# Linear-attention layer, then softmax-attention layer with tree-routed feed-forward, over eight sequences

A Trainium2 kernel in raw Bass, and a series of changes to it. Each change is traced through the code, then its result is given.

The kernel runs two phases one after the other, each with its own instruction stream per engine. The first loops over two groups of four sequences and eight chunks of 128 tokens, and writes `x_mid`; the second loops over the eight sequences, reads `x_mid` and writes `out`. TensorE fills eight PSUM banks that `Groups` deals out in a fixed order, and ScalarE and VectorE drain them. One `filled` and one `drained` semaphore per bank count fills and, outside the set-up groups, drains across both phases, and `Groups.filled`, `Groups.free` and `Groups.drained` turn a group's name and the loop index into thresholds. VectorE orders its own dependent steps by `dve_step`, which `settle()` waits on, and further semaphores order the DMA transfers and the SBUF buffers between engines.

## The inputs

The reference program's inputs, by name, type and shape:

~~~text
L0_attn_x: float32 [8, 1024, 128]
L0_attn_ln1_g: float32 [128]
L0_attn_ln1_b: float32 [128]
L0_attn_Wq: float32 [128, 1024]
L0_attn_Wk: float32 [128, 1024]
L0_attn_Wv: float32 [128, 1024]
L0_attn_Wo: float32 [1024, 128]
L0_attn_ln2_g: float32 [128]
L0_attn_ln2_b: float32 [128]
L0_attn_Wf1: float32 [128, 512]
L0_attn_Wf2: float32 [512, 128]
L0_ffn_ln1_g: float32 [128]
L0_ffn_ln1_b: float32 [128]
L0_ffn_w1: float32 [512, 128]
L0_ffn_b1: float32 [512]
L0_ffn_ln2_g: float32 [512]
L0_ffn_ln2_b: float32 [512]
L0_ffn_w2: float32 [128, 512]
L0_ffn_b2: float32 [128]
L1_attn_norm_w: float32 [128]
L1_attn_Wq: float32 [128, 128]
L1_attn_Wk: float32 [128, 64]
L1_attn_Wv: float32 [128, 64]
L1_attn_Wo: float32 [128, 128]
L1_attn_gate: float32 []
L1_attn_log_temperature: float32 []
L1_ffn_q_node_w: float32 [15, 128]
L1_ffn_q_node_b: float32 [15]
L1_ffn_q_w1: float32 [16, 128, 64]
L1_ffn_q_b1: float32 [16, 64]
L1_ffn_q_w2: float32 [16, 64, 128]
L1_ffn_q_b2: float32 [16, 128]
L1_ffn_k_node_w: float32 [15, 128]
L1_ffn_k_node_b: float32 [15]
L1_ffn_k_w1: float32 [16, 128, 64]
L1_ffn_k_b1: float32 [16, 64]
L1_ffn_k_w2: float32 [16, 64, 128]
L1_ffn_k_b2: float32 [16, 128]
L1_ffn_v_node_w: float32 [15, 128]
L1_ffn_v_node_b: float32 [15]
L1_ffn_v_w1: float32 [16, 128, 64]
L1_ffn_v_b1: float32 [16, 64]
L1_ffn_v_w2: float32 [16, 64, 128]
L1_ffn_v_b2: float32 [16, 128]
~~~

## The kernel

This version passes the check below. Parts that the changes do not touch are left out, as marked.

~~~python
from contextlib import ExitStack
import numpy as np
import concourse.bass as bass
from concourse import mybir
F32 = mybir.dt.float32
F32R = mybir.dt.float32r
BF16 = mybir.dt.bfloat16
I32 = mybir.dt.int32
ALU = mybir.AluOpType
ACT = mybir.ActivationFunctionType
AX = mybir.AxisListType
P = 128
NBANK = 8
class Groups:
    def __init__(self, names, before, undrained=(0,) * NBANK, held=(), held_banks=()):
        self.undrained = undrained
        self.slot, count = {}, [0] * NBANK
        rings = {False: [k for k in range(NBANK) if k not in held_banks], True: list(held_banks)}
        turn = {False: 0, True: 0}
        for name in names:
            own = name[0] in held
            k = rings[own][turn[own] % len(rings[own])]
            turn[own] += 1
            self.slot[name] = (k, count[k])
            count[k] += 1
        self.before, self.per = list(before), count
    def after(self, rounds):
        return [b + rounds * p for b, p in zip(self.before, self.per)]
    def filled(self, name, i):
        k, u = self.slot[name]
        return i * self.per[k] + (self.before[k] + u + 1)
    def free(self, name, i):
        k, u = self.slot[name]
        return i * self.per[k] + (self.before[k] - self.undrained[k] + u)
    def drained(self, name, i):
        return self.free(name, i) + 1
def build(nc, t):
    NB, T, D = t["L0_attn_x"].shape
    H, DH = 16, 64
    HF = t["L0_attn_Wf1"].shape[1]
    NS = 4
    NC = T // P
    NG = NB // NS
    NM = H * DH // P
    NF = HF // P
    W = 96
    ROUND = 12582912.0
    ctx = ExitStack()
    sb = lambda name, shape, dt=F32: ctx.enter_context(nc.sbuf_tensor(name, shape, dt))
    sem = lambda name: ctx.enter_context(nc.semaphore(name))
    with ctx:
        bank = [ctx.enter_context(nc.psum_tensor(f"bank{k}", [P, 512], F32)) for k in range(NBANK)]
        filled = [sem(f"filled{k}") for k in range(NBANK)]
        drained = [sem(f"drained{k}") for k in range(NBANK)]
        ident = sb("ident", [P, P])
        x_mid = t["x_mid"]
        const_loaded = sem("const_loaded")
        setup = Groups([("wsum", 0), ("wsum", 1)] + [("wT", j, h) for j in range(2) for h in range(1)],
                       [0] * NBANK)
        order_a = [("x1T",)]
        order_a += [("q", m) for m in range(NM)] + [("k", m) for m in range(NM)]
        order_a += [("v", s, h) for s in range(NS) for h in range(2)]
        order_a += [("kt", s, h) for s in range(NS) for h in range(2)]
        NQ = H // 4
        steps = []
        for n in range(NS * NQ + 4):
            if n < NS * NQ:
                steps.append(("sc", n))
            if 0 <= n - 2 < NS * NQ:
                steps.append(("av", n - 2))
                if (n - 2) % NQ == NQ - 1:
                    steps += [("st", (n - 2) // NQ, r) for r in range(3)]
            if 0 <= n - 4 and (n - 4) % 2 == 1:
                steps.append(("tr", (n - 4) // 2))
        order_a += steps
        order_a += [("wo",), ("x2T",)] + [("f1", m) for m in range(NF)] + [("f2",), ("x3T",)]
        order_a += [("w1", s) for s in range(NS)] + [("hT", m) for m in range(NF)] + [("w2",)]
        ga = Groups(order_a, setup.after(1), setup.after(1))
        phase_a(nc, t, ctx, bank, filled, drained, setup, ga, steps, ident)
        phase_b(nc, t, ctx, bank, filled, drained, ga, NG * NC, ident)
def phase_a(nc, t, ctx, bank, filled, drained, setup, ga, steps, ident):
    NB, T, D = t["L0_attn_x"].shape
    H, DH, NS, W = 16, 64, 4, 96
    HF = t["L0_attn_Wf1"].shape[1]
    NC, NG, NM, NF, NQ = T // P, NB // NS, H * DH // P, HF // P, H // 4
    ROUND = 12582912.0
    PAIRS = [(0, 3), (3, 6), (6, 8)]
    with ExitStack() as stack:
        sb = lambda name, shape, dt=F32: stack.enter_context(nc.sbuf_tensor(name, shape, dt))
        sem = lambda name: ctx.enter_context(nc.semaphore(name))
# ... lines 91 to 109 left out
        QT = sb("QT", [P, NM, NS * P])
        KBD = sb("KBD", [P, NM, 2, NS * P])
        Ktok = sb("Ktok", [P, NS, H, DH])
        V = sb("V", [P, NS, H, W])
        S = sb("S", [P, NS, NM, 2, W])
        PT = sb("PT", [P, 4, 4, P])
        AO = sb("AO", [P, 2, H * DH])
        rden = sb("rden", [P, 2, 4])
        GT = sb("GT", [P, NF, NS * P])
        hb = sb("hb", [P, NS, HF])
        pad = sb("pad", [P, 1])
        bst = sb("bst", [P, NS, 6])
        mv = sb("mv", [P, NS, 2])
        rs = sb("rs", [P, 4, 32])
        w1raw, w2raw = hb[:, 0, :], hb[:, 1, :]
        wabs = rs[:, 3, 0:4]
        x_loaded, x_used = sem("x_loaded"), sem("x_used")
        xn_ready = sem("xn_ready")
# ... lines 128 to 140 left out
        ITER = NG * NC
        block = stack.enter_context(nc.Block())
        def tile_of(ap, g, c):
            return ap.rearrange("b (c p) d -> p b c d", p=P)[:, bass.ds(g * NS, NS), bass.ds(c, 1), :] \
                .rearrange("p b c d -> p (b c) d")
        @block.sync
        def _(sp):
            for dst, src in ((w1raw.rearrange("p (m d) -> p m d", m=NF), t["L0_ffn_w1"].rearrange("(m p) d -> p m d", p=P)),
                             (w2raw, t["L0_ffn_w2"]), (ident[:, :], t["c_ident"]), (mask[:, :], t["c_mask"])):
                sp.dma_start(dst, src).then_inc(w_loaded, 16)
            for n, name in enumerate(("L0_attn_ln1_g", "L0_attn_ln1_b", "L0_attn_ln2_g", "L0_attn_ln2_b", "L0_ffn_ln1_g", "L0_ffn_ln1_b")):
                sp.dma_start(lng[:, n:n + 1], t[name].rearrange("(p a) -> p a", a=1)).then_inc(w2_loaded, 16)
            for n, name in enumerate(("L0_ffn_ln2_g", "L0_ffn_ln2_b")):
                for m in range(NF):
                    sp.dma_start(hln[:, n, m:m + 1], t[name][m * P:(m + 1) * P].rearrange("(p a) -> p a", a=1)).then_inc(w2_loaded, 16)
            for n, name in enumerate(("L0_attn_Wq", "L0_attn_Wk", "L0_attn_Wv")):
                sp.dma_start(wqkv[:, n, :], t[name]).then_inc(w2_loaded, 16)
            sp.dma_start(wo[:, :, :], t["L0_attn_Wo"].rearrange("(m p) d -> p m d", p=P)).then_inc(w2_loaded, 16)
            sp.dma_start(wf1[:, :], t["L0_attn_Wf1"]).then_inc(w2_loaded, 16)
            sp.dma_start(wf2[:, :, :], t["L0_attn_Wf2"].rearrange("(m p) d -> p m d", p=P)).then_inc(w2_loaded, 16)
            sp.dma_start(b1r[:, :], t["L0_ffn_b1"].rearrange("(a n) -> a n", a=1).broadcast_to([P, HF])).then_inc(w2_loaded, 16)
            sp.dma_start(b2r[:, :], t["L0_ffn_b2"].rearrange("(a n) -> a n", a=1).broadcast_to([P, D])).then_inc(w2_loaded, 16)
            with sp.Fori(0, NG) as g:
                with sp.Fori(0, NC) as c:
                    i = g * NC + c
                    sp.wait_ge(x_used, i)
                    sp.dma_start(xs[:, :, :], tile_of(t["L0_attn_x"], g, c)).then_inc(x_loaded, 16)
        W2_DMAS = 6 + 2 * NF + 3 + 3 + 2
        @block.gpsimd
        def _(pool):
            pool.memset(ones[:, :], 1.0).then_inc(zeroed, 1)
            pool.memset(KBD[:, :, :, :], 0.0).then_inc(zeroed, 1)
            pool.memset(S[:, :, :, :, :], 0.0).then_inc(zeroed, 1)
            pool.memset(V[:, :, :, DH + 1:W], 0.0).then_inc(zeroed, 1)
            pool.memset(V[:, :, :, DH:DH + 1], 1.0).then_inc(zeroed, 1)
            with pool.Fori(0, NG) as g:
                with pool.Fori(0, NC) as c:
                    i = g * NC + c
                    pool.wait_ge(xo_ready, i + 1)
                    pool.dma_start(tile_of(t["x_mid"], g, c), xo[:, :, :]).then_inc(xo_stored, 16)
            pool.wait_ge(xo_stored, 16 * ITER)
        @block.scalar
        def _(act):
            act.wait_ge(w_loaded, 64)
            act.activation(tmp[:, 0, :], w1raw, ACT.Abs, accum_out=wabs[:, 0:1]).then_inc(wabs_ready, 1)
            act.activation(tmp[:, 1, :], w2raw, ACT.Abs, accum_out=wabs[:, 1:2]).then_inc(wabs_ready, 1)
            act.wait_ge(w2_loaded, 16 * W2_DMAS)
            def full(name, i):
                act.wait_ge(filled[ga.slot[name][0]], ga.filled(name, i))
                return bank[ga.slot[name][0]]
            with act.Fori(0, NG) as g:
                with act.Fori(0, NC) as c:
                    i = g * NC + c
                    def drain(name, out, in_, func, **kw):
                        return act.activation(out, in_, func, **kw)
                    def affineT(name, n, k):
                        ps = full(name, i)
                        act.activation(hT[:, :], ps[:, :], ACT.Identity, scale=lng[:, 2 * n:2 * n + 1],
                                       bias=lng[:, 2 * n + 1:2 * n + 2]).then_inc(drained[ga.slot[name][0]], 1)
                    affineT(("x1T",), 0, 0)
                    for n in range(2 * NM):
                        act.wait_ge(tmin_ready, i * (2 * NM) + (n + 1))
                        act.activation(tmp[:, n % 4, :], tmp[:, n % 4, :], ACT.Exp).then_inc(texp_ready, 1)
                    for s in range(NS):
                        for h in range(2):
                            ps = full(("v", s, h), i)
                            act.activation(V[:, s, 8 * h:8 * h + 8, 0:DH], ps[:, :].rearrange("p (h d) -> p h d", d=DH),
                                           ACT.Copy).then_inc(drained[ga.slot[("v", s, h)][0]], 1)
                    for s in range(NS):
                        for h in range(2):
                            ps = full(("kt", s, h), i)
                            act.activation(Ktok[:, s, 8 * h:8 * h + 8, :], ps[:, :].rearrange("p (m d) -> p m d", d=DH),
                                           ACT.Copy).then_inc(drained[ga.slot[("kt", s, h)][0]], 1)
                    for step in steps:
                        if step[0] == "tr":
                            s, half = step[1] // 2, step[1] % 2
                            ps = full(step, i)
                            act.activation(QT[:, 4 * half:4 * half + 4, s * P:(s + 1) * P],
                                           ps[:, :].rearrange("p (m q) -> p m q", q=P),
                                           ACT.Copy).then_inc(drained[ga.slot[step][0]], 1)
                    affineT(("x2T",), 1, 1)
                    for m in range(NF):
                        ps = full(("f1", m), i)
                        act.activation(GT[:, m, :], ps[:, :], ACT.Gelu).then_inc(drained[ga.slot[("f1", m)][0]], 1)
                    affineT(("x3T",), 2, 2)
                    for s in range(NS):
                        act.wait_ge(drained[ga.slot[("w1", s)][0]], ga.drained(("w1", s), i))
                        act.activation(hb[:, s, :], hb[:, s, :], ACT.Gelu).then_inc(hact_ready, 1)
                    for m in range(NF):
                        ps = full(("hT", m), i)
                        act.activation(GT[:, m, :], ps[:, :], ACT.Identity, scale=hln[:, 0, m:m + 1],
                                       bias=hln[:, 1, m:m + 1]).then_inc(drained[ga.slot[("hT", m)][0]], 1)
        LN = 2 * NS + 12 + NS - 1
        DVE_ITER = 6 * LN + 1 + 2 * NS * NQ + 1
        @block.vector
        def _(dve):
            count = [0]
            base = [0]
            def step(ins):
                count[0] += 1
                ins.then_inc(dve_step, 1)
            def settle():
                dve.wait_ge(dve_step, base[0] + count[0])
            def do(ins):
                step(ins)
                settle()
            def rsqrt(x, n):
                y, u, v = rs[:, 0, 0:n], rs[:, 1, 0:n], rs[:, 2, 0:n]
                do(dve.tensor_scalar(u.bitcast(I32), x.bitcast(I32), 1, None, ALU.logical_shift_right))
                do(dve.tensor_scalar(y.bitcast(I32), u.bitcast(I32), -1.0, float(0x5F3759DF), ALU.mult, ALU.add))
                for _ in range(3):
                    do(dve.tensor_tensor(u, y, y, ALU.mult))
                    do(dve.scalar_tensor_tensor(u, u, -0.5, x, ALU.mult, ALU.mult))
                    do(dve.scalar_tensor_tensor(y, u, 1.5, y, ALU.add, ALU.mult))
                return y
            def layernorm(src, dst, ready):
                for s in range(NS):
                    step(dve.bn_stats(bst[:, s, :], src[:, s, :]))
                settle()
                dve.memset(pad[:, :], 0.0)
                for s in range(NS):
                    step(dve.bn_aggr(mv[:, s, :], bst[:, s, :]))
                settle()
                do(dve.tensor_scalar(rs[:, 3, 0:NS], mv[:, :, 1], 1e-5, None, ALU.add))
                y = rsqrt(rs[:, 3, 0:NS], NS)
                for s in range(NS):
                    ins = dve.tensor_scalar(dst[:, s, :], src[:, s, :], mv[:, s, 0:1], y[:, s:s + 1], ALU.subtract, ALU.mult)
                    if s < NS - 1 or ready is None:
                        step(ins)
                    else:
                        ins.then_inc(ready, 1)
            dve.wait_ge(w_loaded, 64)
            for j, wraw in enumerate((w1raw, w2raw)):
# ... lines 274 to 285 left out
                do(dve.tensor_tensor(q, q, wraw, ALU.subtract))
                dve.tensor_tensor(q, wraw, q, ALU.add).then_inc(wq_ready, 1)
                k = setup.slot[("wT", j, 0)][0]
                dve.wait_ge(filled[k], setup.filled(("wT", j, 0), 0))
                dst = w1T[:, :] if j == 0 else w2T[:, :, :].rearrange("p m d -> p (m d)")
                dve.tensor_copy(dst, bank[k][:, :]).then_inc(wT_ready, 1)
            dve.wait_ge(wT_ready, 2)
            dve.wait_ge(zeroed, 5)
            setup_steps = count[0]
            with dve.Fori(0, NG) as g:
                dve.memset(S[0:DH, :, :, 0, 0:DH + 1], 0.0).then_inc(state_ready, 1)
                dve.memset(S[DH:P, :, :, 1, 0:DH + 1], 0.0).then_inc(state_ready, 1)
                dve.wait_ge(state_ready, g * 2 + 2)
                dve.memset(pad[:, :], 0.0)
                with dve.Fori(0, NC) as c:
                    i = g * NC + c
                    base[0], count[0] = i * DVE_ITER + setup_steps, 0
                    def full(name):
                        dve.wait_ge(filled[ga.slot[name][0]], ga.filled(name, i))
                        return bank[ga.slot[name][0]]
                    def written(name):
                        dve.wait_ge(drained[ga.slot[name][0]], ga.drained(name, i))
                    def freed(name, ins):
                        ins.then_inc(drained[ga.slot[name][0]], 1)
                    dve.wait_ge(x_loaded, i * 16 + 16)
                    layernorm(xs, xn, xn_ready)
                    blocks = [("q", m) for m in range(NM)] + [("k", m) for m in range(NM)]
                    def phi(n):
                        name = blocks[n]
                        ps, m = bank[ga.slot[name][0]], name[1]
                        dve.wait_ge(texp_ready, i * (2 * NM) + (n + 1))
                        e = tmp[:, n % 4, :]
                        if name[0] == "q":
                            ins = dve.scalar_tensor_tensor(QT[:, m, :], ps[:, :], 1.0, e, ALU.add, ALU.max)
                        else:
                            dve.scalar_tensor_tensor(KBD[0:DH, m, 0, :], ps[0:DH, :], 1.0, e[0:DH, :], ALU.add, ALU.max)
                            ins = dve.scalar_tensor_tensor(KBD[DH:P, m, 1, :], ps[DH:P, :], 1.0, e[DH:P, :], ALU.add, ALU.max)
                        freed(name, ins)
# ... lines 324 to 355 left out
                    dve.tensor_tensor(x1[:, :, :], xs[:, :, :], ps[:, :].rearrange("p (s d) -> p s d", d=D), ALU.add)\
                       .then_inc(drained[ga.slot[("wo",)][0]], 1)
                    dve.wait_ge(drained[ga.slot[("wo",)][0]], ga.drained(("wo",), i))
                    layernorm(x1, xn, xn_ready)
                    ps = full(("f2",))
                    freed(("f2",), dve.tensor_tensor(x1[:, :, :], x1[:, :, :], ps[:, :].rearrange("p (s d) -> p s d", d=D), ALU.add))
                    dve.wait_ge(drained[ga.slot[("f2",)][0]], ga.drained(("f2",), i))
                    dve.tensor_tensor(x1[:, :, :], xs[:, :, :], x1[:, :, :], ALU.add).then_inc(x_used, 1)
                    dve.wait_ge(x_used, i + 1)
                    layernorm(x1, xa, None)
                    settle()
                    layernorm(xa, xn, xn_ready)
                    for s in range(NS):
                        ps = full(("w1", s))
                        freed(("w1", s), dve.tensor_tensor(hb[:, s, :], ps[:, :], b1r[:, :], ALU.add))
                        dve.wait_ge(drained[ga.slot[("w1", s)][0]], ga.drained(("w1", s), i))
                    dve.wait_ge(hact_ready, i * NS + NS)
                    layernorm(hb, hb, hn_ready)
                    ps = full(("w2",))
                    freed(("w2",), dve.tensor_tensor(x1[:, :, :], ps[:, :].rearrange("p (s d) -> p s d", d=D),
                                                     b2r[:, :].unsqueeze(1).broadcast_to([P, NS, D]), ALU.add))
                    dve.wait_ge(drained[ga.slot[("w2",)][0]], ga.drained(("w2",), i))
                    do(dve.tensor_tensor(x1[:, :, :], xa[:, :, :], x1[:, :, :], ALU.add))
                    dve.wait_ge(xo_stored, i * 16)
                    layernorm(x1, xo, xo_ready)
                    dve.wait_ge(xo_ready, i + 1)
                    assert count[0] == DVE_ITER, count[0]
        @block.tensor
        def _(pe):
            pe.wait_ge(zeroed, 5)
            pe.wait_ge(w_loaded, 64)
            pe.wait_ge(wabs_ready, 2)
# ... lines 388 to 398 left out
            with pe.Fori(0, NG) as g:
                with pe.Fori(0, NC) as c:
                    i = g * NC + c
                    def take(name):
                        k = ga.slot[name][0]
                        pe.wait_ge(drained[k], ga.free(name, i))
                        return bank[k]
                    def fill(name, ins):
                        ins.then_inc(filled[ga.slot[name][0]], 1)
                    def transposes(name, k):
                        pe.wait_ge(xn_ready, i * 3 + k)
                        ps = take(name)
                        for s in range(NS):
                            ins = pe.transpose(ps[:, s * P:(s + 1) * P], xn[:, s, :], ident[:, :])
                        fill(name, ins)
                    def drained_now(name):
                        k = ga.slot[name][0]
                        pe.wait_ge(drained[k], ga.drained(name, i))
                    transposes(("x1T",), 1)
                    drained_now(("x1T",))
# ... lines 419 to 424 left out
                            ps = take(("v", s, h))
                            fill(("v", s, h), pe.matmul(ps[:, :], hT[:, s * P:(s + 1) * P], wqkv[:, 2, h * 512:(h + 1) * 512], start=True, stop=True))
                    drained_now(("k", NM - 1))
                    drained_now(("k", NM - 2))
                    for s in range(NS):
                        for h in range(2):
                            ps = take(("kt", s, h))
                            for m in range(4):
                                for j in range(2):
                                    ins = pe.matmul(ps[:, m * P:(m + 1) * P], KBD[:, 4 * h + m, j, s * P:(s + 1) * P], ident[:, :],
                                                    start=(j == 0), stop=(j == 1), is_transpose=True)
                            fill(("kt", s, h), ins)
                    pe.wait_ge(state_ready, g * 2 + 2)
                    for s in range(NS):
                        for h in range(2):
                            drained_now(("v", s, h))
                            drained_now(("kt", s, h))
# ... lines 442 to 517 left out
def phase_b(nc, t, ctx, bank, filled, drained, ga, rounds_a, ident):
    NB, T, D = t["L0_attn_x"].shape
    NC = T // P
    NH, KV, HD = 4, 2, 32
    NT, NL, LW = 3, 16, 64
    NM = NL * LW // P
    HC = NC // 2
    TREES = "qkv"
    units = [(j, h) for j in range(NC) for h in range(NH)]
    NU = len(units)
    def pieces(j):
        return [(a, min(4, j + 1 - a)) for a in range(0, j + 1, 4)]
# ... lines 530 to 568 left out
            elif st[1] % NM == 0:
                order.append(("o", f, st[1] // NM))
        order.append(("vt", f))
    order += attn2
    gb = Groups([("pre", 0)] + [("pre", 1)], ga.after(rounds_a), ga.undrained)
    pre = gb
    gb = Groups(order, pre.after(1), [a + b for a, b in zip(ga.undrained, pre.per)], held=("av", "o"), held_banks=(6, 7))
    tgroups = [st for st in attn1 if st[0] == "t"]
    tindex = {st: n for n, st in enumerate(tgroups)}
    NTG = len(tgroups)
    SOFT = 1.0 / np.sqrt(np.float32(D))
    with ExitStack() as stack:
        sb = lambda name, shape, dt=F32: stack.enter_context(nc.sbuf_tensor("b_" + name, shape, dt))
        sem = lambda name: ctx.enter_context(nc.semaphore("b_" + name))
# ... lines 583 to 598 left out
        X = sb("X", [P, NC, D])
        Y = sb("Y", [P, NC, D])
        O = sb("O", [P, NC, D])
# ... lines 602 to 604 left out
        QN = sb("QN", [P, NC, 6, HD])
        QS = sb("QS", [P, NC, NH, 4, HD])
        KS = sb("KS", [P, NC, KV, 4, HD])
        QST = sb("QST", [P, NC, NH, P], F32R)
        KST = sb("KST", [P, KV, T], F32R)
        V = sb("V", [P, NC, 96])
        Pb = sb("Pb", [P, 3, T])
        PTb = sb("PTb", [P, 4, 4, P])
        AO = sb("AO", [P, 2, D])
        AOT = sb("AOT", [P, T])
# ... lines 615 to 619 left out
        Dm = sb("Dm", [96, 4 * P], BF16)
        sel = sb("sel", [P, 4 * P])
        Hb = sb("Hb", [P, 4, 4 * P])
        F = sb("F", [P, 2, T])
        FvT = sb("FvT", [P, 4 * P])
        Fv = sb("Fv", [P, NC, D])
        pad = sb("pad", [P, 1])
        bst = sb("bst", [P, NC, 6])
        mv = sb("mv", [P, NC, 2])
        rs = sb("rs", [P, 4, 48])
        w_loaded, zeroed, pre_ready = sem("w_loaded"), sem("zeroed"), sem("pre_ready")
        x_loaded, x_used = sem("x_loaded"), sem("x_used")
        xn_ready, sq_ready = sem("xn_ready"), sem("sq_ready")
        split_ready = sem("split_ready")
        nb_ready, p_ready, av_done = sem("nb_ready"), sem("p_ready"), sem("av_done")
        y_ready, out_ready, out_stored = sem("y_ready"), sem("out_ready"), sem("out_stored")
        nb2_ready, p2_ready, av2_done = sem("nb2_ready"), sem("p2_ready"), sem("av2_done")
        h_used = sem("h_used")
        dve_step, act_step = sem("dve_step"), sem("act_step")
        block = stack.enter_context(nc.Block())
        column = lambda ap: ap.rearrange("(p a) -> p a", a=1)
        loads = [(wqkv[:, 0:D], t["L1_attn_Wq"]), (wqkv[:, D:D + 64], t["L1_attn_Wk"]), (wqkv[:, D + 64:], t["L1_attn_Wv"]),
                 (wo[:, :], t["L1_attn_Wo"]), (normw[:, :], column(t["L1_attn_norm_w"])),
                 (scal[:, 0:1], t["L1_attn_gate"].rearrange("(p a) -> p a", a=1).broadcast_to([P, 1])),
                 (scal[:, 1:2], t["L1_attn_log_temperature"].rearrange("(p a) -> p a", a=1).broadcast_to([P, 1])),
                 (maskw[:, :, :], t["c_maskw"]), (path[:, :], t["c_path"]), (identb[:, :], t["c_identb"]),
                 (causal[:, :], t["c_causal"]), (nthr[:, 1:2], t["c_comp"])]
        for n, k in enumerate(TREES):
# ... lines 648 to 654 left out
        @block.sync
        def _(sp):
            sp.wait_ge(zeroed, 5)
            for dst, src in loads:
                sp.dma_start(dst, src).then_inc(w_loaded, 16)
            with sp.Fori(0, NB) as b:
                sp.wait_ge(x_used, b * 2)
                sp.dma_start(X[:, :, :], t["x_mid"].rearrange("b (c p) d -> b p c d", p=P)[bass.ds(b, 1), :, :, :]
                             .rearrange("b p c d -> p (b c) d")).then_inc(x_loaded, 16)
        @block.gpsimd
        def _(pool):
            pool.memset(nwraw[:, :], 0.0).then_inc(zeroed, 1)
            pool.memset(nthr[:, :], 0.0).then_inc(zeroed, 1)
            pool.memset(b2[:, :, :], 0.0).then_inc(zeroed, 1)
            pool.memset(b1raw[:, :], 0.0).then_inc(zeroed, 1)
            pool.memset(V[:, :, 64:96], 0.0).then_inc(zeroed, 1)
            with pool.Fori(0, NB) as b:
                for a in range(2):
                    pool.wait_ge(out_ready, b * 2 + (a + 1))
                    pool.dma_start(t["out"].rearrange("b (c p) d -> b p c d", p=P)[bass.ds(b, 1), :, a * HC:(a + 1) * HC, :]
                                   .rearrange("b p c d -> p (b c) d"), O[:, a * HC:(a + 1) * HC, :]).then_inc(out_stored, 16)
            pool.wait_ge(out_stored, 32 * NB)
        def full(eng, name, b):
            k = gb.slot[name][0]
            eng.wait_ge(filled[k], gb.filled(name, b))
            return bank[k]
        def freed(name, ins):
            ins.then_inc(drained[gb.slot[name][0]], 1)
        def evacuated(eng, name, b):
            eng.wait_ge(drained[gb.slot[name][0]], gb.drained(name, b))
        @block.scalar
        def _(act):
            act.wait_ge(w_loaded, 16 * len(loads))
            act.activation(scal[:, 2:3], scal[:, 1:2], ACT.Exp).then_inc(act_step, 1)
            act.wait_ge(act_step, 1)
            act.activation(scal[:, 3:4], scal[:, 2:3], ACT.Copy, scale=-1.0).then_inc(pre_ready, 1)
            with act.Fori(0, NB) as b:
                for a in range(2):
                    ps = full(act, ("xT", a), b)
                    freed(("xT", a), act.activation(hT[:, a * 512:(a + 1) * 512], ps[:, :], ACT.Copy, scale=normw[:, 0:1]))
                for r in range(NC // 2):
                    ps = full(act, ("qkv", r), b)[:, :].rearrange("p (c n) -> p c n", c=2)
                    act.activation(sq[:, 2 * r:2 * r + 2, :], ps[:, :, 0:192], ACT.Square)
                    act.activation(V[:, 2 * r:2 * r + 2, 0:64], ps[:, :, 192:256], ACT.Copy).then_inc(sq_ready, 1)
                for c in range(NC):
                    ps = full(act, ("qt", c), b)
                    freed(("qt", c), act.activation(QST[:, c, :, :].rearrange("p h q -> p (h q)"), ps[:, :], ACT.Copy))
                for r in range(NC // 2):
                    ps = full(act, ("kt", r), b)[:, :].rearrange("p (c v k) -> p v c k", c=2, v=KV)
                    freed(("kt", r), act.activation(KST[:, :, r * 256:(r + 1) * 256].rearrange("p v (c k) -> p v c k", c=2), ps, ACT.Copy))
                for u, (j, h) in enumerate(units):
                    act.wait_ge(nb_ready, b * NU + (u + 1))
                    if u >= 3:
                        act.wait_ge(filled[gb.slot[("t", u - 3, pieces(units[u - 3][0])[-1][0])][0]],
                                    gb.filled(("t", u - 3, pieces(units[u - 3][0])[-1][0]), b))
                    for r, (a, n) in enumerate(pieces(j)):
                        ps = full(act, ("s", u, a), b)
                        act.activation(Pb[:, u % 3, a * P:(a + n) * P], ps[:, 0:n * P], ACT.Exp, scale=scal[:, 2:3], bias=nb[:, u % 4:u % 4 + 1],
                                       accum_out=sums[:, j % 2, h, r:r + 1]).then_inc(drained[gb.slot[("s", u, a)][0]], 1)
                for f in range(2):
                    ps = full(act, ("yT", f), b)
                    freed(("yT", f), act.activation(yT[:, :], ps[:, :], ACT.Copy))
                    ps = full(act, ("sl", f), b)
                    freed(("sl", f), act.activation(sel[:, :], ps[:, :], ACT.Relu, bias=1.0))
                    for st in fff:
                        n = st[1]
                        if st[0] == "h":
                            if n >= 4:
                                act.wait_ge(h_used, (b * 2 + f) * (NT * NM) + (n - 3))
                            ps = full(act, ("h", f, n), b)
                            freed(("h", f, n), act.activation(Hb[:, n % 4, :], ps[:, :], ACT.Relu, bias=b1[:, n:n + 1]))
                    ps = full(act, ("vt", f), b)
                    freed(("vt", f), act.activation(Fv[:, f * HC:(f + 1) * HC, :].rearrange("p c d -> p (c d)"), ps[:, :], ACT.Copy))
                for j in range(NC):
                    act.wait_ge(nb2_ready, b * NC + (j + 1))
                    if j >= 3:
                        act.wait_ge(filled[gb.slot[("T", j - 3, 1)][0]], gb.filled(("T", j - 3, 1), b))
                    for a in range(2):
                        ps = full(act, ("S", j, a), b)
                        act.activation(Pb[:, j % 3, a * 512:(a + 1) * 512], ps[:, :], ACT.Exp, scale=float(SOFT), bias=nb[:, j % 4:j % 4 + 1],
                                       accum_out=sums[:, j // 4, j % 4, a:a + 1]).then_inc(drained[gb.slot[("S", j, a)][0]], 1)
        @block.vector
        def _(dve):
            count, base = [0], [0]
            def step(ins):
                count[0] += 1
                ins.then_inc(dve_step, 1)
            def settle():
                dve.wait_ge(dve_step, base[0] + count[0])
            def do(ins):
                step(ins)
                settle()
            def rsqrt(x, n):
                y, u = rs[:, 0, 0:n], rs[:, 1, 0:n]
                do(dve.tensor_scalar(u.bitcast(I32), x.bitcast(I32), 1, None, ALU.logical_shift_right))
                do(dve.tensor_scalar(y.bitcast(I32), u.bitcast(I32), -1.0, float(0x5F3759DF), ALU.mult, ALU.add))
                for _ in range(3):
                    do(dve.tensor_tensor(u, y, y, ALU.mult))
                    do(dve.scalar_tensor_tensor(u, u, -0.5, x, ALU.mult, ALU.mult))
                    do(dve.scalar_tensor_tensor(y, u, 1.5, y, ALU.add, ALU.mult))
                return y
            def stats(src, cs):
                for c in cs:
                    step(dve.bn_stats(bst[:, c, :], src[:, c, :]))
                settle()
                dve.memset(pad[:, :], 0.0)
                for c in cs:
                    step(dve.bn_aggr(mv[:, c, :], bst[:, c, :]))
                settle()
            def layernorm(src, dst, cs, ready):
                cs = list(cs)
                stats(src, cs)
                do(dve.tensor_scalar(rs[:, 3, 0:len(cs)], mv[:, cs[0]:cs[-1] + 1, 1], 1e-5, None, ALU.add))
                y = rsqrt(rs[:, 3, 0:len(cs)], len(cs))
                for n, c in enumerate(cs):
                    ins = dve.tensor_scalar(dst[:, c, :], src[:, c, :], mv[:, c, 0:1], y[:, n:n + 1], ALU.subtract, ALU.mult)
                    if n < len(cs) - 1:
                        step(ins)
                    else:
                        ins.then_inc(ready, 1)
            dve.wait_ge(w_loaded, 16 * len(loads))
            dve.tensor_scalar(nthr[:, 0:1], nthr[:, 0:1], -1.0, None, ALU.mult).then_inc(dve_step, 1)
            for n, (dst, rows) in enumerate(((nwT[:, :], 96), (b1[:, :], NT * NM))):
                k = pre.slot[("pre", n)][0]
                dve.wait_ge(filled[k], pre.filled(("pre", n), 0))
                dve.tensor_copy(dst, bank[k][:, 0:rows]).then_inc(pre_ready, 1)
            dve.wait_ge(pre_ready, 3)
            dve.wait_ge(zeroed, 5)
            dve.wait_ge(dve_step, 1)
            PER = 299
            with dve.Fori(0, NB) as b:
# ... lines 786 to 822 left out
                for st in attn1:
                    if st[0] == "s":
# ... lines 825 to 828 left out
                        if u >= 4 and a == 0:
                            dve.wait_ge(drained[gb.slot[("s", u - 4, pieces(units[u - 4][0])[-1][0])][0]],
                                        gb.drained(("s", u - 4, pieces(units[u - 4][0])[-1][0]), b))
                        do(dve.tensor_reduce(mx[:, u % 4, a // 4:a // 4 + 1], ps[:, 0:n * P], AX.X, ALU.max))
# ... lines 833 to 845 left out
                    elif st[0] == "av" and units[st[1]][1] == NH - 1:
                        j = units[st[1]][0]
                        u = st[1]
                        last = ("s", u, pieces(j)[-1][0])
                        dve.wait_ge(drained[gb.slot[last][0]], gb.drained(last, b))
                        r = rsum[:, j % 2, :]
                        if len(pieces(j)) == 2:
# ... lines 853 to 866 left out
                for a in range(2):
                    ps = full(dve, ("wo", a), b)[:, :].rearrange("p (c d) -> p c d", d=D)
                    cs = slice(a * HC, (a + 1) * HC)
                    freed(("wo", a), dve.scalar_tensor_tensor(Y[:, cs, :], ps, scal[:, 0:1], X[:, cs, :], ALU.mult, ALU.add))
                    evacuated(dve, ("wo", a), b)
                    dve.tensor_tensor(Y[:, cs, :], Y[:, cs, :], X[:, cs, :], ALU.add).then_inc(x_used, 1)
                    dve.wait_ge(x_used, b * 2 + (a + 1))
                    layernorm(Y, Y, range(a * HC, (a + 1) * HC), y_ready)
                for f in range(2):
                    ps = full(dve, ("nd", f), b)
                    freed(("nd", f), dve.tensor_scalar(Dm[:, :], ps[0:96, :], nthr[:, 0:1], nthr[:, 1:2], ALU.is_ge, ALU.subtract))
                    for k in range(NT):
                        ps = full(dve, ("o", f, k), b)
                        dst = F[:, k, f * 512:(f + 1) * 512] if k < 2 else FvT[:, :]
                        freed(("o", f, k), dve.tensor_copy(dst, ps[:, :]))
                dve.wait_ge(out_stored, b * 32)
                for st in attn2:
                    j = st[1]
                    if st[0] == "S":
                        a = st[2]
                        ps = full(dve, st, b)
                        if a == 0 and j >= 4:
# ... lines 889 to 896 left out
                            dve.wait_ge(av2_done, b * NC + (j - 1))
                        ps = full(dve, st, b)
                        freed(st, dve.tensor_copy(PTb[:, (2 * j + a) % 4, :, :].rearrange("p k q -> p (k q)"), ps[:, :]))
                    else:
                        evacuated(dve, ("S", j, 1), b)
                        r = rsum[:, j % 2, 0:1]
                        do(dve.tensor_tensor(r, sums[:, j // 4, j % 4, 0:1], sums[:, j // 4, j % 4, 1:2], ALU.add))
                        do(dve.reciprocal(r, r))
                        ps = full(dve, st, b)
                        freed(st, dve.scalar_tensor_tensor(O[:, j, :], ps[:, 0:D], r, Y[:, j, :], ALU.mult, ALU.add))
                        evacuated(dve, st, b)
                        if j % HC == HC - 1:
                            layernorm(O, O, range(j - HC + 1, j + 1), out_ready)
                assert count[0] == PER, (count[0], PER)
        @block.tensor
        def _(pe):
            pe.wait_ge(w_loaded, 16 * len(loads))
            for n, (src, rows) in enumerate(((nwraw, 96), (b1raw, NT * NM))):
                k = pre.slot[("pre", n)][0]
                pe.transpose(bank[k][:, 0:rows], src[:, :], ident[0:rows, 0:rows]).then_inc(filled[k], 1)
            pe.wait_ge(pre_ready, 3)
            pe.wait_ge(zeroed, 5)
            with pe.Fori(0, NB) as b:
                def take(name):
                    k = gb.slot[name][0]
                    pe.wait_ge(drained[k], gb.free(name, b))
                    return bank[k]
                def fill(name, ins):
                    ins.then_inc(filled[gb.slot[name][0]], 1)
                def ready(name):
                    evacuated(pe, name, b)
# ... lines 928 to 955 left out
                for st in attn1:
# ... lines 957 to 973 left out
                    elif st[0] == "av":
# ... lines 975 to 983 left out
                        if h == NH - 1:
                            pe.wait_ge(av_done, b * NU + (u + 1))
                            pe.nop().then_inc(filled[gb.slot[("av", j)][0]], 1)
                    else:
                        j = st[1]
# ... lines 989 to 998 left out
                for f in range(2):
                    pe.wait_ge(y_ready, b * 2 + (f + 1))
                    ps = take(("yT", f))
                    for c in range(HC):
# ... lines 1003 to 1060 left out
def tree_constants(trees=3, depth=4, width=64):
    import ml_dtypes
    BIG = 2.0 ** 100
# ... lines 1064 to 1088 left out
def kernel(**inputs):
# ... lines 1090 to 1097 left out
    for name, a in arrays.items():
        t[name] = nc.dram_tensor(name, a.shape, mybir.dt.from_np(a.dtype), kind="ExternalInput").ap()
    shape = arrays["L0_attn_x"].shape
    t["out"] = nc.dram_tensor("out", shape, F32, kind="ExternalOutput").ap()
    t["x_mid"] = nc.dram_tensor("x_mid", shape, F32, kind="Internal").ap()
# ... lines 1103 to 1105 left out
~~~

## The check

Each version is built for the chip and then run in the instruction-level simulator with its race detector on. The run must end, and the outputs must be finite and agree with the reference within bounds. A version can fail by a data race (a PSUM bank conflict among them), a semaphore race, a deadlock, NaN or inf, wrong values, a read of memory that it has not written, or a refusal by the build. The simulator fills memory that was never written with NaN and refuses most reads of bytes that still belong to an earlier tile.

## Change 1, to the kernel above

~~~diff
--- before.py
+++ after.py
@@ -209,7 +209,7 @@
                     for s in range(NS):
                         for h in range(2):
                             ps = full(("kt", s, h), i)
-                            act.activation(Ktok[:, s, 8 * h:8 * h + 8, :], ps[:, :].rearrange("p (m d) -> p m d", d=DH),
+                            act.activation(Ktok[:, s, h:H:2, :], ps[:, :].rearrange("p (m d) -> p m d", d=DH),
                                            ACT.Copy).then_inc(drained[ga.slot[("kt", s, h)][0]], 1)
                     for step in steps:
                         if step[0] == "tr":
@@ -256,8 +256,8 @@
             def layernorm(src, dst, ready):
                 for s in range(NS):
                     step(dve.bn_stats(bst[:, s, :], src[:, s, :]))
+                dve.wait_ge(zeroed, 5)
                 settle()
-                dve.memset(pad[:, :], 0.0)
                 for s in range(NS):
                     step(dve.bn_aggr(mv[:, s, :], bst[:, s, :]))
                 settle()
@@ -295,8 +295,8 @@
             with dve.Fori(0, NG) as g:
                 dve.memset(S[0:DH, :, :, 0, 0:DH + 1], 0.0).then_inc(state_ready, 1)
                 dve.memset(S[DH:P, :, :, 1, 0:DH + 1], 0.0).then_inc(state_ready, 1)
+                dve.wait_ge(zeroed, 5)
                 dve.wait_ge(state_ready, g * 2 + 2)
-                dve.memset(pad[:, :], 0.0)
                 with dve.Fori(0, NC) as c:
                     i = g * NC + c
                     base[0], count[0] = i * DVE_ITER + setup_steps, 0
@@ -428,11 +428,11 @@
                     drained_now(("k", NM - 2))
                     for s in range(NS):
                         for h in range(2):
+                            pe.wait_ge(zeroed, 5)
                             ps = take(("kt", s, h))
-                            for m in range(4):
-                                for j in range(2):
-                                    ins = pe.matmul(ps[:, m * P:(m + 1) * P], KBD[:, 4 * h + m, j, s * P:(s + 1) * P], ident[:, :],
-                                                    start=(j == 0), stop=(j == 1), is_transpose=True)
+                            r = slice(h * DH, (h + 1) * DH)
+                            for m in range(NM):
+                                ins = pe.transpose(ps[:, m * DH:(m + 1) * DH], KBD[r, m, h, s * P:(s + 1) * P], ident[r, r])
                             fill(("kt", s, h), ins)
                     pe.wait_ge(state_ready, g * 2 + 2)
                     for s in range(NS):
@@ -623,7 +623,6 @@
         F = sb("F", [P, 2, T])
         FvT = sb("FvT", [P, 4 * P])
         Fv = sb("Fv", [P, NC, D])
-        pad = sb("pad", [P, 1])
         bst = sb("bst", [P, NC, 6])
         mv = sb("mv", [P, NC, 2])
         rs = sb("rs", [P, 4, 48])
@@ -756,8 +755,8 @@
             def stats(src, cs):
                 for c in cs:
                     step(dve.bn_stats(bst[:, c, :], src[:, c, :]))
+                dve.wait_ge(zeroed, 5)
                 settle()
-                dve.memset(pad[:, :], 0.0)
                 for c in cs:
                     step(dve.bn_aggr(mv[:, c, :], bst[:, c, :]))
                 settle()
~~~

The change transposes only one diagonal block of `KBD` per head, stores `Ktok` with a head stride of two, and puts `zeroed` waits near where the `pad` memsets stood and before the `take` of each `kt` bank. Two things are to be checked: whether the head each `pe.transpose` writes is the head `Ktok[:, s, h:H:2, :]` stores, and whether `settle()` alone orders the `bst` writes before `bn_aggr` reads them.

`phi` writes rows 0 to 63 of key block m to `KBD[0:DH, m, 0, :]`, which is head 2m, and rows 64 to 127 to `KBD[DH:P, m, 1, :]`, head 2m + 1. For a given h, `r` covers rows 64h to 64h + 63, so `KBD[r, m, h, s * P:(s + 1) * P]` is head 2m + h, and `ident[r, r]` is the identity on the same rows. Its transpose fills columns 64m to 64m + 63; eight of them fill the 512 columns. The m-th head of `Ktok[:, s, h:H:2, :]` is also 2m + h, so the two agree. `fill` hangs on the last transpose, and the Trainium skill's page "TensorE: Matmul & The Clock Gate" states that matmuls complete in program order. The eight `kt` groups of a trip take eight different banks, so transposes from different row halves do not share a bank.

Each `bn_stats` goes through `step`, which adds one to `count[0]` and one to `dve_step`. `settle()` waits for the full count, so every `bst` write is complete before `bn_aggr`. The removed memsets wrote only `pad` and incremented nothing, so no threshold moves. Besides the memset in `stats`, only the removed declaration named `pad` among the printed lines of `phase_b`. The `zeroed` waits ask for 5, the number of memsets that open each `pool` stream without a wait.

Verdict: it passes the check.

Result: the version passed the check.

## Change 2, to the kernel above

~~~diff
--- before.py
+++ after.py
@@ -209,7 +209,7 @@
                     for s in range(NS):
                         for h in range(2):
                             ps = full(("kt", s, h), i)
-                            act.activation(Ktok[:, s, 8 * h:8 * h + 8, :], ps[:, :].rearrange("p (m d) -> p m d", d=DH),
+                            act.activation(Ktok[:, s, h:H:2, :], ps[:, :].rearrange("p (m d) -> p m d", d=DH),
                                            ACT.Copy).then_inc(drained[ga.slot[("kt", s, h)][0]], 1)
                     for step in steps:
                         if step[0] == "tr":
@@ -295,8 +295,8 @@
             with dve.Fori(0, NG) as g:
                 dve.memset(S[0:DH, :, :, 0, 0:DH + 1], 0.0).then_inc(state_ready, 1)
                 dve.memset(S[DH:P, :, :, 1, 0:DH + 1], 0.0).then_inc(state_ready, 1)
+                dve.wait_ge(zeroed, 5)
                 dve.wait_ge(state_ready, g * 2 + 2)
-                dve.memset(pad[:, :], 0.0)
                 with dve.Fori(0, NC) as c:
                     i = g * NC + c
                     base[0], count[0] = i * DVE_ITER + setup_steps, 0
@@ -756,8 +756,8 @@
             def stats(src, cs):
                 for c in cs:
                     step(dve.bn_stats(bst[:, c, :], src[:, c, :]))
+                dve.wait_ge(zeroed, 5)
                 settle()
-                dve.memset(pad[:, :], 0.0)
                 for c in cs:
                     step(dve.bn_aggr(mv[:, c, :], bst[:, c, :]))
                 settle()
~~~

The change stores each drained `kt` bank into every second head of `Ktok` and replaces two of the `pad` memsets with waits on `zeroed`. Two things are to be checked: whether the heads that `pe.matmul` places in the `("kt", s, h)` bank are those `Ktok[:, s, h:H:2, :]` names, and whether `settle()` in `stats` orders `bst` before `bn_aggr` without the memset.

`pe` keeps the matmul form. For `("kt", s, h)` the loop `for m in range(4):` writes columns 128m to 128m + 127 from `KBD[:, 4 * h + m, j, s * P:(s + 1) * P]` with j = 0 and 1. Block 4h + m holds heads 8h + 2m and 8h + 2m + 1, so strip c of 64 columns, c = 0 to 7, is head 8h + c. `act` now stores strip c at head 2c + h of `Ktok[:, s, h:H:2, :]`.

The indices 8h + c and 2c + h are equal only for c = 7h. Heads 0 and 15 land in place; the other fourteen do not: head 1 goes to 2 and head 8 goes to 1. Eight strips of 64 fit the slice, so nothing refuses the store. `V[:, s, 8 * h:8 * h + 8, 0:DH]` keeps head order, so for fourteen heads the keys and values at one index belong to different heads.

In `stats` every `bn_stats` goes through `step`, and `settle()` waits for that count; the memset wrote only `pad` and incremented nothing. That place holds. The order is intact, and the keys are misplaced, so the output values are wrong.

Verdict: it gives wrong values.

Result: the version gave wrong values.

~~~text
output 0 (8, 1024, 128): relative error 4.754e-01 (under 2e-2 is asked for); farthest at (2, 371, 63): 2.238920211791992 for -1.6675386428833008
~~~

## Change 3, to the kernel above

~~~diff
--- before.py
+++ after.py
@@ -11,6 +11,7 @@
 AX = mybir.AxisListType
 P = 128
 NBANK = 8
+PRIMED = 1
 class Groups:
     def __init__(self, names, before, undrained=(0,) * NBANK, held=(), held_banks=()):
         self.undrained = undrained
@@ -31,7 +32,7 @@
         return i * self.per[k] + (self.before[k] + u + 1)
     def free(self, name, i):
         k, u = self.slot[name]
-        return i * self.per[k] + (self.before[k] - self.undrained[k] + u)
+        return i * self.per[k] + (self.before[k] - self.undrained[k] + u + PRIMED)
     def drained(self, name, i):
         return self.free(name, i) + 1
 def build(nc, t):
@@ -118,6 +119,7 @@
         GT = sb("GT", [P, NF, NS * P])
         hb = sb("hb", [P, NS, HF])
         pad = sb("pad", [P, 1])
+        prime = sb("prime", [P, 1])
         bst = sb("bst", [P, NS, 6])
         mv = sb("mv", [P, NS, 2])
         rs = sb("rs", [P, 4, 32])
@@ -163,11 +165,13 @@
             with sp.Fori(0, NG) as g:
                 with sp.Fori(0, NC) as c:
                     i = g * NC + c
-                    sp.wait_ge(x_used, i)
+                    sp.wait_ge(x_used, i + PRIMED)
                     sp.dma_start(xs[:, :, :], tile_of(t["L0_attn_x"], g, c)).then_inc(x_loaded, 16)
         W2_DMAS = 6 + 2 * NF + 3 + 3 + 2
         @block.gpsimd
         def _(pool):
+            for primed in drained + [x_used, xo_stored]:
+                pool.memset(prime[:, :], 0.0).then_inc(primed, PRIMED)
             pool.memset(ones[:, :], 1.0).then_inc(zeroed, 1)
             pool.memset(KBD[:, :, :, :], 0.0).then_inc(zeroed, 1)
             pool.memset(S[:, :, :, :, :], 0.0).then_inc(zeroed, 1)
@@ -178,7 +182,7 @@
                     i = g * NC + c
                     pool.wait_ge(xo_ready, i + 1)
                     pool.dma_start(tile_of(t["x_mid"], g, c), xo[:, :, :]).then_inc(xo_stored, 16)
-            pool.wait_ge(xo_stored, 16 * ITER)
+            pool.wait_ge(xo_stored, 16 * ITER + PRIMED)
         @block.scalar
         def _(act):
             act.wait_ge(w_loaded, 64)
@@ -361,7 +365,7 @@
                     freed(("f2",), dve.tensor_tensor(x1[:, :, :], x1[:, :, :], ps[:, :].rearrange("p (s d) -> p s d", d=D), ALU.add))
                     dve.wait_ge(drained[ga.slot[("f2",)][0]], ga.drained(("f2",), i))
                     dve.tensor_tensor(x1[:, :, :], xs[:, :, :], x1[:, :, :], ALU.add).then_inc(x_used, 1)
-                    dve.wait_ge(x_used, i + 1)
+                    dve.wait_ge(x_used, i + (PRIMED + 1))
                     layernorm(x1, xa, None)
                     settle()
                     layernorm(xa, xn, xn_ready)
@@ -376,7 +380,7 @@
                                                      b2r[:, :].unsqueeze(1).broadcast_to([P, NS, D]), ALU.add))
                     dve.wait_ge(drained[ga.slot[("w2",)][0]], ga.drained(("w2",), i))
                     do(dve.tensor_tensor(x1[:, :, :], xa[:, :, :], x1[:, :, :], ALU.add))
-                    dve.wait_ge(xo_stored, i * 16)
+                    dve.wait_ge(xo_stored, i * 16 + PRIMED)
                     layernorm(x1, xo, xo_ready)
                     dve.wait_ge(xo_ready, i + 1)
                     assert count[0] == DVE_ITER, count[0]
@@ -624,6 +628,7 @@
         FvT = sb("FvT", [P, 4 * P])
         Fv = sb("Fv", [P, NC, D])
         pad = sb("pad", [P, 1])
+        prime = sb("prime", [P, 1])
         bst = sb("bst", [P, NC, 6])
         mv = sb("mv", [P, NC, 2])
         rs = sb("rs", [P, 4, 48])
@@ -658,11 +663,13 @@
             for dst, src in loads:
                 sp.dma_start(dst, src).then_inc(w_loaded, 16)
             with sp.Fori(0, NB) as b:
-                sp.wait_ge(x_used, b * 2)
+                sp.wait_ge(x_used, b * 2 + PRIMED)
                 sp.dma_start(X[:, :, :], t["x_mid"].rearrange("b (c p) d -> b p c d", p=P)[bass.ds(b, 1), :, :, :]
                              .rearrange("b p c d -> p (b c) d")).then_inc(x_loaded, 16)
         @block.gpsimd
         def _(pool):
+            for primed in (x_used, out_stored):
+                pool.memset(prime[:, :], 0.0).then_inc(primed, PRIMED)
             pool.memset(nwraw[:, :], 0.0).then_inc(zeroed, 1)
             pool.memset(nthr[:, :], 0.0).then_inc(zeroed, 1)
             pool.memset(b2[:, :, :], 0.0).then_inc(zeroed, 1)
@@ -673,7 +680,7 @@
                     pool.wait_ge(out_ready, b * 2 + (a + 1))
                     pool.dma_start(t["out"].rearrange("b (c p) d -> b p c d", p=P)[bass.ds(b, 1), :, a * HC:(a + 1) * HC, :]
                                    .rearrange("b p c d -> p (b c) d"), O[:, a * HC:(a + 1) * HC, :]).then_inc(out_stored, 16)
-            pool.wait_ge(out_stored, 32 * NB)
+            pool.wait_ge(out_stored, 32 * NB + PRIMED)
         def full(eng, name, b):
             k = gb.slot[name][0]
             eng.wait_ge(filled[k], gb.filled(name, b))
@@ -870,7 +877,7 @@
                     freed(("wo", a), dve.scalar_tensor_tensor(Y[:, cs, :], ps, scal[:, 0:1], X[:, cs, :], ALU.mult, ALU.add))
                     evacuated(dve, ("wo", a), b)
                     dve.tensor_tensor(Y[:, cs, :], Y[:, cs, :], X[:, cs, :], ALU.add).then_inc(x_used, 1)
-                    dve.wait_ge(x_used, b * 2 + (a + 1))
+                    dve.wait_ge(x_used, b * 2 + (a + 1 + PRIMED))
                     layernorm(Y, Y, range(a * HC, (a + 1) * HC), y_ready)
                 for f in range(2):
                     ps = full(dve, ("nd", f), b)
@@ -879,7 +886,7 @@
                         ps = full(dve, ("o", f, k), b)
                         dst = F[:, k, f * 512:(f + 1) * 512] if k < 2 else FvT[:, :]
                         freed(("o", f, k), dve.tensor_copy(dst, ps[:, :]))
-                dve.wait_ge(out_stored, b * 32)
+                dve.wait_ge(out_stored, b * 32 + PRIMED)
                 for st in attn2:
                     j = st[1]
                     if st[0] == "S":
~~~

The change has `pool` memsets of `prime` add one to `drained`, `x_used`, `xo_stored` and `out_stored`, and raises waits on them by `PRIMED`. Two things are to be checked: whether `xo_stored` and `out_stored` may take a compute increment of one beside DMA increments of 16, and whether every wait on a primed semaphore, in both phases, counts that increment exactly once.

`xo_stored` and `out_stored` each get 1 from a memset and 16 per store, and their waits become 16i + 1 and 32b + 1, so the arithmetic closes. The Trainium skill's page "DMA: Bandwidth & Descriptors" asks for a dedicated semaphore that is 0 at its first DMA, which these no longer are. That is a second fault, and no store runs before the memsets ahead of it.

The printed waits count the prime once: `x_used` is i + 2 after `dve` adds its one in trip i, and `drained` is primed only in `phase_a`, while `before` carries no prime into `phase_b`.

What decides is `prime`. `drained + [x_used, xo_stored]` gives ten `pool` memsets, all writing the same `prime[:, :]`, with no wait between them. By the skill's page "GPSIMD Engine Reference", completion of one Pool instruction does not hold back the next. The memset for `drained[1]` therefore rewrites bytes whose write for `drained[0]` no wait orders before it, and the race detector rejects the first such pair. A chip would not be harmed by that pair, since both write 0.0 and no printed line reads `prime`.

Verdict: it fails with a data race.

Result: the version failed with a data race.

~~~text
RaceCondition: Single-core race (core 0)
WRITE(prime) without proper synchronization with prior op WRITE(prime) which is Pool instruction #5, but this WRITE is only synchronized with Pool instructions through #4.
Prior Instruction I-112 :  PL Memset out=[dt.float32@prime_set:[[1, 128], [1, 1]]] mode=Const constant=0  update:S[drained0]++1
Current Instruction I-113 :  PL Memset out=[dt.float32@prime_set:[[1, 128], [1, 1]]] mode=Const constant=0  update:S[drained1]++1
~~~
